# A change to a kernel

A Trainium2 kernel in raw Bass. Each change is traced through the code before it is run; then its result is given, and at the end why.

## The inputs

From the reference program:

~~~python
kernel_name = 'mk_seq_postln_d1_jaxref_r4_5dc73c'
_drawn_inputs = setup_inputs
def setup_inputs(seed: int=0):
    np.random.seed(seed)
    _w = jnp.asarray
    def _L0_attn_setup():
        import jax, jax.numpy as jnp
        import numpy as np
        B, L, D = (8, 1024, 256)
        key = jax.random.key(seed)
        k1, k2, k3, k4, k5 = jax.random.split(key, 5)
        s = 1.0 / np.sqrt(D)
        return {'x': jax.random.normal(k1, (B, L, D), dtype=jnp.float32), 'Wg': jax.random.uniform(k2, (1, D), dtype=jnp.float32, minval=-s, maxval=s), 'bg': jax.random.uniform(k3, (1,), dtype=jnp.float32, minval=-s, maxval=s), 'Wout': jax.random.uniform(k4, (D, D), dtype=jnp.float32, minval=-s, maxval=s), 'bout': jax.random.uniform(k5, (D,), dtype=jnp.float32, minval=-s, maxval=s)}
    _L0_attn_in = _L0_attn_setup()
    def _L0_ffn_setup():
        import jax, jax.numpy as jnp
        import numpy as np
        DIM = 256
        def _reference_tuple_inner(x, W_r, W_k, W_v, mu_r, mu_k):
            B, T, C = x.shape
            x_prev = jnp.concatenate([jnp.zeros((B, 1, C), x.dtype), x[:, :-1, :]], axis=1)
            xr = mu_r * x + (1.0 - mu_r) * x_prev
            xk = mu_k * x + (1.0 - mu_k) * x_prev
            r = jax.nn.sigmoid(jnp.einsum('btc,dc->btd', xr, W_r))
            k = jnp.einsum('btc,dc->btd', xk, W_k)
            k_act = jnp.square(jax.nn.relu(k))
            out = r * jnp.einsum('btc,dc->btd', k_act, W_v)
            new_state = x[:, -1, :]
            return (out, new_state)
        key = jax.random.key(seed)
        ks = jax.random.split(key, 6)
        B, T, C = (8, 512, DIM)
        x = jax.random.normal(ks[0], (B, T, C), dtype=jnp.float32)
        s = 1.0 / np.sqrt(C)
        W_r = jax.random.uniform(ks[1], (C, C), jnp.float32, -s, s)
        W_k = jax.random.uniform(ks[2], (C, C), jnp.float32, -s, s)
        W_v = jax.random.uniform(ks[3], (C, C), jnp.float32, -s, s)
        mu_r = jax.random.uniform(ks[4], (C,), jnp.float32)
        mu_k = jax.random.uniform(ks[5], (C,), jnp.float32)
        return {'x': x, 'W_r': W_r, 'W_k': W_k, 'W_v': W_v, 'mu_r': mu_r, 'mu_k': mu_k}
    _L0_ffn_in = _L0_ffn_setup()
    _d = {'L0_attn_x': _L0_attn_in['x'], 'L0_attn_Wg': _L0_attn_in['Wg'], 'L0_attn_bg': _L0_attn_in['bg'], 'L0_attn_Wout': _L0_attn_in['Wout'], 'L0_attn_bout': _L0_attn_in['bout'], 'L0_ffn_W_r': _L0_ffn_in['W_r'], 'L0_ffn_W_k': _L0_ffn_in['W_k'], 'L0_ffn_W_v': _L0_ffn_in['W_v'], 'L0_ffn_mu_r': _L0_ffn_in['mu_r'], 'L0_ffn_mu_k': _L0_ffn_in['mu_k']}
    _x0 = _d['L0_attn_x']
    _d['L0_attn_x'] = jax.random.normal(jax.random.fold_in(jax.random.key(seed), 1), (2, 2048, 256), dtype=_x0.dtype)
    del _x0
    return _d
def setup_inputs(seed=0):
    import zlib
    import numpy as np
    out = dict(_drawn_inputs(seed))
    spreads = {}
    factors = {'L0_ffn_W_r': 3.084, 'L0_ffn_mu_r': 6.452}
    for name, (base, spread) in spreads.items():
        noise = np.random.default_rng([zlib.crc32(name.encode()), seed]).standard_normal(out[name].shape)
        drawn = base * np.exp(spread * noise) if base else spread * noise
        out[name] = jnp.asarray(drawn.astype(out[name].dtype))
    for name, factor in factors.items():
        out[name] = (out[name] * factor).astype(out[name].dtype)
    return out
~~~

## The kernel

This version passes the check below.

~~~python
from contextlib import ExitStack
import concourse.bass as bass
from concourse import mybir
P = 128
GROUP = 512
TILES = GROUP // P
ALU = mybir.AluOpType
ACT = mybir.ActivationFunctionType
F32 = mybir.dt.float32
F32R = mybir.dt.float32r
EPS = 1e-5
LO_ROW = 32
WARM_UP = (10, 6, 12)
class Step:
    def __init__(self, j, b):
        self.j, self.b = j, b
    def after(self, n=1):
        return Step(self.j + (self.b + n) // 2, (self.b + n) % 2)
    def count(self, each=1, part=None):
        return (self.j * 2 + self.b) * each + (each if part is None else part)
def build(nc, x, Wg, bg, WoutT, bout, WrT, WkT, WvT, mus, out):
    B, T, C = x.shape
    HALVES = C // P
    STEPS = B * T // GROUP
    assert B == 2 and C == 2 * P and T % GROUP == 0 and STEPS >= 6
    x_steps = x.rearrange("b (j k p) c -> b j p k c", p=P, k=TILES)
    out_steps = out.rearrange("b (j k p) c -> b j p k c", p=P, k=TILES)
    def rows(w):
        return w.rearrange("(h p) n -> p h n", p=P)
    with ExitStack() as ctx:
        def sb(name, shape, dtype=F32):
            return ctx.enter_context(nc.sbuf_tensor(name, shape, dtype))
        def psum(name, shape):
            return ctx.enter_context(nc.psum_tensor(name, shape, F32))
        def sem(name):
            return ctx.enter_context(nc.semaphore(name))
        wout = sb("wout", [P, HALVES, C])
        wk = sb("wk", [P, HALVES, C])
        wr = sb("wr", [P, HALVES, C])
        wv = sb("wv", [P, HALVES, C])
        wg_rows = sb("wg_rows", [P, C])
        wout_hi = sb("wout_hi", [P, HALVES, C], F32R)
        wout_lo = sb("wout_lo", [P, HALVES, C], F32R)
        wk_hi = sb("wk_hi", [P, HALVES, C], F32R)
        wk_lo = sb("wk_lo", [P, HALVES, C], F32R)
        wv_hi = sb("wv_hi", [P, HALVES, C], F32R)
        wv_lo = sb("wv_lo", [P, HALVES, C], F32R)
        bout_row = sb("bout_row", [P, C])
        bout_parts = sb("bout_parts", [P, C], F32R)
        bout_hi = sb("bout_hi", [P, C], F32R)
        ones = sb("ones", [P, P], F32R)
        bg_col = sb("bg_col", [P, 1])
        mu = sb("mu", [P, 2, HALVES])
        one_minus_mu = sb("one_minus_mu", [P, 2, HALVES])
        ident = sb("ident", [P, P])
        minus_half = sb("minus_half", [P, TILES])
        minus_one = sb("minus_one", [P, TILES])
        eps = sb("eps", [P, TILES])
        settled_pool = sb("settled_pool", [P, 1])
        settled_dve = sb("settled_dve", [P, 1])
        x_tok = [sb(f"x_tok{b}", [P, TILES, C]) for b in range(2)]
        gated_x = [sb(f"gated_x{b}", [P, TILES, C]) for b in range(2)]
        gate = [sb(f"gate{b}", [P, 3, TILES]) for b in range(2)]
        decay = [sb(f"decay{b}", [P, GROUP]) for b in range(2)]
        hidden = [sb(f"hidden{b}", [P, HALVES, GROUP]) for b in range(2)]
        y_tok = [sb(f"y_tok{b}", [P, TILES, C]) for b in range(2)]
        shifted = [sb(f"shifted{b}", [P, 2, HALVES, GROUP + 1]) for b in range(2)]
        z2 = [sb(f"z2_{b}", [P, TILES, C]) for b in range(2)]
        out_last = sb("out_last", [P, TILES, C])
        out_tok = [sb(f"out_tok{b}", [P, TILES, C]) for b in range(2)]
        dot_terms = sb("dot_terms", [P, 2, TILES, C])
        z1 = sb("z1", [P, TILES, C])
        stats = sb("stats", [P, 2, TILES, 6])
        moments = sb("moments", [P, 2, TILES, 2])
        norm = sb("norm", [P, 2, 4, TILES])
        mixed = sb("mixed", [P, 2, HALVES, GROUP])
        mixed_hi = sb("mixed_hi", [P, HALVES, GROUP], F32R)
        mixed_lo = sb("mixed_lo", [P, HALVES, GROUP], F32R)
        hidden_hi = [sb(f"hidden_hi{b}", [P, HALVES, GROUP], F32R) for b in range(2)]
        hidden_lo = [sb(f"hidden_lo{b}", [P, HALVES, GROUP], F32R) for b in range(2)]
        relu_k = sb("relu_k", [P, HALVES, GROUP])
        k_act = sb("k_act", [P, HALVES, GROUP])
        k_hi = sb("k_hi", [P, HALVES, GROUP], F32R)
        k_lo = sb("k_lo", [P, HALVES, GROUP], F32R)
        r_gate = sb("r_gate", [P, TILES, C])
        rv = sb("rv", [P, TILES, C])
        pair_yT_r = [psum(f"pair_yT_r{h}", [P, GROUP]) for h in range(2)]
        pair_gx_attn = [psum(f"pair_gx_attn{h}", [P, GROUP]) for h in range(2)]
        pair_k_v = [psum(f"pair_k_v{h}", [P, GROUP]) for h in range(2)]
        decay_ps = [psum(f"decay_ps{b}", [P, GROUP]) for b in range(2)]
        s_x = [sem(f"s_x{b}") for b in range(2)]
        s_x_first = [sem(f"s_x_first{h}") for h in range(2)]
        s_gate_w = sem("s_gate_w")
        s_bout = sem("s_bout")
        s_wout = sem("s_wout")
        s_mu = sem("s_mu")
        s_wk = sem("s_wk")
        s_wr = sem("s_wr")
        s_wv = sem("s_wv")
        s_ident = sem("s_ident")
        s_const = sem("s_const")
        s_zeros = sem("s_zeros")
        s_omm = sem("s_omm")
        s_bias_zero = sem("s_bias_zero")
        s_bias_hi = sem("s_bias_hi")
        s_bias = sem("s_bias")
        s_wout_hi = sem("s_wout_hi")
        s_wout_lo = sem("s_wout_lo")
        s_wk_hi = sem("s_wk_hi")
        s_wk_lo = sem("s_wk_lo")
        s_wv_hi = sem("s_wv_hi")
        s_wv_lo = sem("s_wv_lo")
        s_dot = sem("s_dot")
        s_gate = sem("s_gate")
        s_one_minus = sem("s_one_minus")
        s_gx = sem("s_gx")
        s_decay_t = sem("s_decay_t")
        s_gx_t = sem("s_gx_t")
        s_decay = sem("s_decay")
        s_scan = sem("s_scan")
        s_hidden_hi = sem("s_hidden_hi")
        s_hidden_lo = sem("s_hidden_lo")
        s_attn = sem("s_attn")
        s_z1 = sem("s_z1")
        s_st1 = sem("s_st1")
        s_mom1 = sem("s_mom1")
        s_ln1 = sem("s_ln1")
        s_y = sem("s_y")
        s_yT = sem("s_yT")
        s_carry = sem("s_carry")
        s_shift = sem("s_shift")
        s_mix_k = sem("s_mix_k")
        s_mix_r = sem("s_mix_r")
        s_mixed_hi = sem("s_mixed_hi")
        s_mixed_lo = [sem(f"s_mixed_lo{h}") for h in range(2)]
        s_k = sem("s_k")
        s_relu = sem("s_relu")
        s_kact = sem("s_kact")
        s_k_hi = sem("s_k_hi")
        s_k_lo = sem("s_k_lo")
        s_r = sem("s_r")
        s_sig = sem("s_sig")
        s_v = sem("s_v")
        s_rv = sem("s_rv")
        s_z2 = sem("s_z2")
        s_st2 = sem("s_st2")
        s_mom2 = sem("s_mom2")
        s_ln2 = sem("s_ln2")
        s_out = sem("s_out")
        s_last_act = sem("s_last_act")
        s_last_dve = sem("s_last_dve")
        s_last_stored = [sem(f"s_last_stored{h}") for h in range(2)]
        s_stored = [sem(f"s_stored{b}") for b in range(2)]
        def starts(step, before):
            return isinstance(step.j, int) and 2 * step.j + step.b < before
        def all_steps(engine, body):
            body(Step(0, 0), STEPS - 1)
            with engine.Fori(0, STEPS // 2 - 2) as i:
                body(Step(i, 1), 3)
                body(Step(i, 1).after(1), 3)
            for n in range(STEPS - 3, STEPS):
                body(Step(n // 2, n % 2), STEPS - 1 - n)
        LAST = Step(STEPS // 2 - 1, 1)
        def y_banks(to_come):
            return pair_yT_r if to_come else pair_gx_attn
        def k_banks(to_come):
            return pair_k_v if to_come else pair_yT_r
        def r_banks(to_come):
            return pair_yT_r if to_come else pair_gx_attn
        def flat(t):
            return t[:, :, :].rearrange("p k c -> p (k c)")
        def pair(t, h):
            return t[:, 2 * h:2 * h + 2, :].rearrange("p k c -> p (k c)")
        block = ctx.enter_context(nc.Block())
        @block.sync
        def _(sp):
            def load(step):
                if not starts(step, 2):
                    sp.wait_ge(s_z1, step.after(-2).count(2))
                sp.dma_start(x_tok[step.b][:, :, :], x_steps[step.b, step.j]).then_inc(s_x[step.b], 16)
            def store(step):
                sp.wait_ge(s_out, step.count())
                sp.dma_start(out_steps[step.b, step.j], out_tok[step.b][:, :, :]).then_inc(s_stored[step.b], 16)
            def body(step, to_come):
                if to_come >= 3:
                    load(step.after(3))
                if not starts(step, 1):
                    store(step.after(-1))
            for b in range(2):
                sp.sem_inc(s_stored[b], 16)
            for h in range(2):
                sp.dma_start(x_tok[0][:, 2 * h:2 * h + 2, :], x_steps[0, 0][:, 2 * h:2 * h + 2, :]).then_inc(s_x_first[h], 16)
            sp.dma_start(wout[:, :, :], rows(WoutT)).then_inc(s_wout, 16)
            load(Step(0, 1))
            sp.dma_start(wk[:, :, :], rows(WkT)).then_inc(s_wk, 16)
            sp.dma_start(wv[:, :, :], rows(WvT)).then_inc(s_wv, 16)
            sp.dma_start(wr[:, :, :], rows(WrT)).then_inc(s_wr, 16)
            load(Step(1, 0))
            all_steps(sp, body)
            sp.wait_ge(s_last_dve, 1)
            sp.dma_start(out_steps[LAST.b, LAST.j][:, 2:4, :], out_last[:, 2:4, :]).then_inc(s_last_stored[1], 16)
            sp.wait_ge(s_stored[0], 16 * (STEPS // 2 + 1))
            sp.wait_ge(s_stored[1], 16 * (STEPS // 2))
            for h in range(2):
                sp.wait_ge(s_last_stored[h], 16)
        @block.gpsimd
        def _(pool):
            gp = nc.gpsimd
            gp.memset(ident[:, :], 0.0).then_inc(s_const, 1)
            pool.wait_ge(s_const, 1)
            gp.affine_select(out=ident[:, :], in_=ident[:, :], compare_op=ALU.not_equal, fill=1.0, base=0,
                             pattern=[[-1, P]], channel_multiplier=1).then_inc(s_ident, 1)
            for tile, value in ((minus_half, -0.5), (minus_one, -1.0), (eps, EPS)):
                gp.memset(tile[:, :], value).then_inc(s_const, 1)
            pool.wait_ge(s_const, 4)
            def split_mixed(step, h):
                pool.wait_ge(s_mixed_hi, step.count(2, h + 1))
                gp.tensor_tensor(mixed_lo[:, h, :], mixed[:, 0, h, :], mixed_hi[:, h, :].bitcast(F32),
                                 ALU.subtract).then_inc(s_mixed_lo[h], 1)
            def weight_low(w, w_hi, w_lo, s_high, s_low):
                pool.wait_ge(s_high, 1)
                gp.tensor_tensor(flat(w_lo), flat(w), flat(w_hi).bitcast(F32), ALU.subtract).then_inc(s_low, 1)
            def split_hidden(step):
                for h in range(HALVES):
                    pool.wait_ge(s_hidden_hi, step.count(2, h + 1))
                    gp.tensor_tensor(hidden_lo[step.b][:, h, :], hidden[step.b][:, h, :], hidden_hi[step.b][:, h, :].bitcast(F32),
                                     ALU.subtract).then_inc(s_hidden_lo, 1)
            def scale_and_offset(n, s_small, s_moments, step):
                pool.wait_ge(s_moments, step.count())
                gp.tensor_tensor(norm[:, n, 0, :], moments[:, n, :, 1], eps[:, :], ALU.add).then_inc(s_small, 1)
                gp.tensor_tensor(norm[:, n, 1, :], moments[:, n, :, 0], minus_one[:, :], ALU.mult).then_inc(s_small, 1)
                pool.wait_ge(s_small, step.count(4, 2))
                gp.tensor_tensor(norm[:, n, 2, :], norm[:, n, 0, :], minus_half[:, :], ALU.pow).then_inc(s_small, 1)
                pool.wait_ge(s_small, step.count(4, 3))
                gp.tensor_tensor(norm[:, n, 3, :], norm[:, n, 1, :], norm[:, n, 2, :], ALU.mult).then_inc(s_small, 1)
            def residual2(step):
                for h in range(2):
                    pool.wait_ge(s_rv, step.count(2, h + 1))
                    gp.tensor_tensor(pair(z2[step.b], h), pair(rv, h), pair(y_tok[step.b], h), ALU.add).then_inc(s_z2, 1)
            def norm2(step):
                if not starts(step, 2):
                    pool.wait_ge(s_stored[step.b], step.j * 16 + 16)
                pool.wait_ge(s_ln2, step.count(4, 4))
                gp.tensor_tensor(settled_pool[:, :], norm[:, 1, 3, 0:1], norm[:, 1, 2, 0:1], ALU.mult)
                for k in range(TILES):
                    last = gp.tensor_scalar(out_tok[step.b][:, k, :], z2[step.b][:, k, :], norm[:, 1, 2, k:k + 1],
                                            norm[:, 1, 3, k:k + 1], ALU.mult, ALU.add)
                last.then_inc(s_out, 1)
            def body(step, to_come):
                if to_come >= 1:
                    split_mixed(step, 0)
                if not starts(step, 1):
                    residual2(step.after(-1))
                if to_come >= 1:
                    scale_and_offset(0, s_ln1, s_mom1, step.after(1))
                if to_come >= 2:
                    split_hidden(step.after(2))
                if not starts(step, 1):
                    scale_and_offset(1, s_ln2, s_mom2, step.after(-1))
                    norm2(step.after(-1))
            weight_low(wout, wout_hi, wout_lo, s_wout_hi, s_wout_lo)
            weight_low(wk, wk_hi, wk_lo, s_wk_hi, s_wk_lo)
            weight_low(wv, wv_hi, wv_lo, s_wv_hi, s_wv_lo)
            scale_and_offset(0, s_ln1, s_mom1, Step(0, 0))
            all_steps(pool, body)
            scale_and_offset(1, s_ln2, s_mom2, LAST)
        @block.scalar
        def _(act):
            sc = nc.scalar
            sc.preload_act_table(ACT.Sigmoid)
            act.dma_start(wg_rows[:, :], Wg.to_broadcast([P, C])).then_inc(s_gate_w, 16)
            act.dma_start(bg_col[:, :], bg.rearrange("(a n) -> a n", a=1).to_broadcast([P, 1])).then_inc(s_gate_w, 16)
            for row in (0, LO_ROW):
                act.dma_start(bout_row[row:row + 1, :], bout.rearrange("(a n) -> a n", a=1)).then_inc(s_bout, 16)
            act.dma_start(mu[:, :, :], mus).then_inc(s_mu, 16)
            def gates(step):
                b = step.b
                act.wait_ge(s_dot, step.count(4))
                if not starts(step, 2):
                    act.wait_ge(s_decay_t, step.after(-2).count())
                    act.wait_ge(s_gx_t, step.after(-2).count(2))
                sc.activation(gate[b][:, 1, :], gate[b][:, 0, :], ACT.Sigmoid, bias=bg_col[:, 0:1]).then_inc(s_gate, 1)
                act.wait_ge(s_gate, step.count())
                sc.activation(gate[b][:, 2, :], gate[b][:, 1, :], ACT.Identity, scale=-1.0, bias=1.0).then_inc(s_one_minus, 1)
            def gated(step):
                b = step.b
                for k in range(TILES):
                    last = sc.activation(gated_x[b][:, k, :], x_tok[b][:, k, :], ACT.Copy, scale=gate[b][:, 1, k:k + 1])
                last.then_inc(s_gx, 1)
            def copy_decay(step):
                b = step.b
                act.wait_ge(s_decay_t, step.count())
                if not starts(step, 2):
                    act.wait_ge(s_scan, step.after(-2).count(2))
                sc.activation(decay[b][:, :], decay_ps[b][:, :], ACT.Copy).then_inc(s_decay, 1)
            def shift(step, banks):
                b = step.b
                w = shifted[b]
                if not starts(step, 2):
                    act.wait_ge(s_mix_r, step.after(-2).count(2))
                sc.activation(w[:, :, :, 0:1], w[:, :, :, GROUP:GROUP + 1], ACT.Copy).then_inc(s_carry, 1)
                act.wait_ge(s_carry, step.count())
                for h in range(HALVES):
                    act.wait_ge(s_yT, step.count(2, h + 1))
                    for n in range(2):
                        last = sc.activation(w[:, n, h, 1:GROUP + 1], banks[h][:, :], ACT.Copy,
                                             scale=one_minus_mu[:, n, h:h + 1])
                    last.then_inc(s_shift, 1)
            def mixed_high(step, h):
                act.wait_ge(s_mix_k, step.count(2, h + 1))
                sc.activation(mixed_hi[:, h, :], mixed[:, 0, h, :], ACT.Copy).then_inc(s_mixed_hi, 1)
            def weight_high(w, w_hi, s_loaded, s_high):
                act.wait_ge(s_loaded, 16)
                sc.activation(flat(w_hi), flat(w), ACT.Copy).then_inc(s_high, 1)
            def hidden_high(step):
                for h in range(HALVES):
                    act.wait_ge(s_scan, step.count(2, h + 1))
                    sc.activation(hidden_hi[step.b][:, h, :], hidden[step.b][:, h, :], ACT.Copy).then_inc(s_hidden_hi, 1)
            def norm1(step, tiles=range(TILES)):
                act.wait_ge(s_ln1, step.count(4))
                for k in tiles:
                    sc.activation(y_tok[step.b][:, k, :], z1[:, k, :], ACT.Identity, scale=norm[:, 0, 2, k:k + 1],
                                  bias=norm[:, 0, 3, k:k + 1]).then_inc(s_y, 1)
            def relu_squared(step, to_come):
                for h in range(HALVES):
                    act.wait_ge(s_k, step.count(2, h + 1))
                    sc.activation(relu_k[:, h, :], k_banks(to_come)[h][:, :], ACT.Relu).then_inc(s_relu, 1)
                if to_come >= 2:
                    copy_decay(step.after(2))
                for h in range(HALVES):
                    act.wait_ge(s_relu, step.count(2, h + 1))
                    sc.activation(k_act[:, h, :], relu_k[:, h, :], ACT.Square).then_inc(s_kact, 1)
                for h in range(HALVES):
                    act.wait_ge(s_kact, step.count(2, h + 1))
                    sc.activation(k_hi[:, h, :], k_act[:, h, :], ACT.Copy).then_inc(s_k_hi, 1)
            def r_sigmoid(step, banks, h):
                if banks is not pair_yT_r:
                    act.wait_ge(s_rv, step.after(-1).count(2))
                act.wait_ge(s_r, step.count(2, h + 1))
                sc.activation(pair(r_gate, h), banks[h][:, :], ACT.Sigmoid).then_inc(s_sig, 1)
            def body(step, to_come):
                shift(step, y_banks(to_come))
                mixed_high(step, 0)
                if to_come >= 2:
                    gates(step.after(2))
                mixed_high(step, 1)
                if to_come >= 2:
                    gated(step.after(2))
                relu_squared(step, to_come)
                if to_come == 1:
                    norm1(step.after(1), (0, 1))
                if to_come >= 2:
                    hidden_high(step.after(2))
                r_sigmoid(step, r_banks(to_come), 0)
                if to_come >= 2:
                    norm1(step.after(1))
                r_sigmoid(step, r_banks(to_come), 1)
            act.wait_ge(s_gate_w, 32)
            gates(Step(0, 0))
            weight_high(wout, wout_hi, s_wout, s_wout_hi)
            act.wait_ge(s_bout, 16 * 2)
            act.wait_ge(s_bias_zero, 2)
            sc.activation(bout_parts[0:1, :], bout_row[0:1, :], ACT.Copy).then_inc(s_bias, 1)
            sc.activation(bout_hi[LO_ROW:LO_ROW + 1, :], bout_row[LO_ROW:LO_ROW + 1, :], ACT.Copy).then_inc(s_bias_hi, 1)
            copy_decay(Step(0, 0))
            hidden_high(Step(0, 0))
            weight_high(wk, wk_hi, s_wk, s_wk_hi)
            weight_high(wv, wv_hi, s_wv, s_wv_hi)
            gates(Step(0, 1))
            gated(Step(0, 1))
            copy_decay(Step(0, 1))
            hidden_high(Step(0, 1))
            norm1(Step(0, 0), (0, 1))
            act.wait_ge(s_omm, 1)
            act.wait_ge(s_zeros, 4)
            all_steps(act, body)
            act.wait_ge(s_ln2, LAST.count(4))
            for k in (0, 1):
                last = sc.activation(out_last[:, k, :], z2[LAST.b][:, k, :], ACT.Identity,
                                     scale=norm[:, 1, 2, k:k + 1], bias=norm[:, 1, 3, k:k + 1])
            last.then_inc(s_last_act, 1)
            act.wait_ge(s_last_act, 1)
            act.dma_start(out_steps[LAST.b, LAST.j][:, 0:2, :], out_last[:, 0:2, :]).then_inc(s_last_stored[0], 16)
        @block.vector
        def _(dve):
            v = nc.vector
            def gate_dot(step, tiles=range(TILES)):
                b = step.b
                if not starts(step, 1):
                    dve.wait_ge(s_x[b], (step.j + b) * 16)
                if not starts(step, 2):
                    dve.wait_ge(s_gate, step.after(-2).count())
                for k in tiles:
                    if starts(step, 1) and k % 2 == 0:
                        dve.wait_ge(s_x_first[k // 2], 16)
                    v.tensor_tensor_reduce(out=dot_terms[:, b, k, :], in0=x_tok[b][:, k, :], in1=wg_rows[:, :],
                                           scale=1.0, scalar=0.0, op0=ALU.mult, op1=ALU.add,
                                           accum_out=gate[b][:, 0, k:k + 1]).then_inc(s_dot, 1)
            def scan(step):
                b = step.b
                dve.wait_ge(s_decay, step.count())
                if not starts(step, 2):
                    dve.wait_ge(s_scan, step.after(-2).count(2))
                    dve.wait_ge(s_hidden_hi, step.after(-2).count(2))
                    dve.wait_ge(s_hidden_lo, step.after(-2).count(2))
                for h in range(HALVES):
                    dve.wait_ge(s_gx_t, step.count(2, h + 1))
                    v.tensor_tensor_scan(hidden[b][:, h, :], decay[b][:, :], pair_gx_attn[h][:, :],
                                         hidden[b][:, h, GROUP - 1:GROUP], ALU.mult, ALU.add).then_inc(s_scan, 1)
            def residual2(step, h):
                dve.wait_ge(s_rv, step.count(2, h + 1))
                v.tensor_tensor(pair(z2[step.b], h), pair(rv, h), pair(y_tok[step.b], h), ALU.add).then_inc(s_z2, 1)
            def bn_stats(n, z, s_ready, s_st, step, h):
                dve.wait_ge(s_ready, step.count(2, h + 1))
                for k in (2 * h, 2 * h + 1):
                    last = v.bn_stats(stats[:, n, k, :], z[:, k, :])
                last.then_inc(s_st, 1)
            def bn_aggr(n, s_st, s_mom, step):
                dve.wait_ge(s_st, step.count(2))
                v.tensor_copy(settled_dve[:, :], stats[:, n, 0, 0:1])
                for k in range(TILES):
                    last = v.bn_aggr(moments[:, n, k, :], stats[:, n, k, :])
                last.then_inc(s_mom, 1)
            def tile_stats(n, z, s_ready, s_st, s_mom, step):
                for h in range(2):
                    bn_stats(n, z, s_ready, s_st, step, h)
                bn_aggr(n, s_st, s_mom, step)
            def residual1(step, h, banks=pair_gx_attn):
                dve.wait_ge(s_attn, step.count(2, h + 1))
                v.tensor_tensor(pair(z1, h), banks[h][:, :], pair(x_tok[step.b], h), ALU.add).then_inc(s_z1, 1)
            def split_k(step, h):
                dve.wait_ge(s_k_hi, step.count(2, h + 1))
                v.tensor_tensor(k_lo[:, h, :], k_act[:, h, :], k_hi[:, h, :].bitcast(F32), ALU.subtract).then_inc(s_k_lo, 1)
            def mix(step, banks, n, h):
                dve.wait_ge(s_shift, step.count(2, h + 1))
                v.scalar_tensor_tensor(out=mixed[:, n, h, :], in0=banks[h][:, :], scalar=mu[:, n, h:h + 1],
                                       in1=shifted[step.b][:, n, h, 0:GROUP], op0=ALU.mult,
                                       op1=ALU.add).then_inc((s_mix_k, s_mix_r)[n], 1)
            def split_mixed(step, h):
                dve.wait_ge(s_mixed_hi, step.count(2, h + 1))
                v.tensor_tensor(mixed_lo[:, h, :], mixed[:, 0, h, :], mixed_hi[:, h, :].bitcast(F32),
                                ALU.subtract).then_inc(s_mixed_lo[h], 1)
            def norm1(step, tiles):
                dve.wait_ge(s_ln1, step.count(4))
                for k in tiles:
                    v.tensor_scalar(y_tok[step.b][:, k, :], z1[:, k, :], norm[:, 0, 2, k:k + 1], norm[:, 0, 3, k:k + 1],
                                    ALU.mult, ALU.add).then_inc(s_y, 1)
            def gate_v(step, h):
                dve.wait_ge(s_v, step.count(2, h + 1))
                dve.wait_ge(s_sig, step.count(2, h + 1))
                v.tensor_tensor(pair(rv, h), pair_k_v[h][:, :], pair(r_gate, h), ALU.mult).then_inc(s_rv, 1)
            def split_hidden(step):
                b = step.b
                for h in range(HALVES):
                    dve.wait_ge(s_hidden_hi, step.count(2, h + 1))
                    v.tensor_tensor(hidden_lo[b][:, h, :], hidden[b][:, h, :], hidden_hi[b][:, h, :].bitcast(F32),
                                    ALU.subtract).then_inc(s_hidden_lo, 1)
            def body(step, to_come):
                last = to_come == 0
                if not last:
                    for h in range(HALVES):
                        for n in range(2):
                            mix(step, y_banks(to_come), n, h)
                    split_mixed(step, 1)
                    residual1(step.after(1), 0)
                    residual1(step.after(1), 1)
                    tile_stats(0, z1, s_z1, s_st1, s_mom1, step.after(1))
                if to_come >= 2:
                    scan(step.after(2))
                before = step.after(-1)
                if last:
                    bn_stats(1, z2[before.b], s_z2, s_st2, before, 0)
                split_k(step, 0)
                split_k(step, 1)
                if to_come == 1:
                    norm1(step.after(1), (2, 3))
                if last:
                    bn_stats(1, z2[before.b], s_z2, s_st2, before, 1)
                    bn_aggr(1, s_st2, s_mom2, before)
                elif not starts(step, 1):
                    tile_stats(1, z2[before.b], s_z2, s_st2, s_mom2, before)
                if to_come == 1:
                    gate_v(step, 0)
                    mix(step.after(1), y_banks(0), 0, 0)
                    mix(step.after(1), y_banks(0), 0, 1)
                    for h in range(HALVES):
                        split_mixed(step.after(1), h)
                    for h in range(HALVES):
                        mix(step.after(1), y_banks(0), 1, h)
                    gate_v(step, 1)
                elif not last:
                    for h in range(2):
                        gate_v(step, h)
                        if to_come >= 3:
                            gate_dot(step.after(3), (2 * h, 2 * h + 1))
            v.memset(bout_parts[:, :].bitcast(F32), 0.0).then_inc(s_bias_zero, 1)
            v.memset(ones[:, :].bitcast(F32), 1.0).then_inc(s_bias_zero, 1)
            for b in range(2):
                v.memset(hidden[b][:, :, GROUP - 1:GROUP], 0.0).then_inc(s_zeros, 1)
                v.memset(shifted[b][:, :, :, GROUP:GROUP + 1], 0.0).then_inc(s_zeros, 1)
            dve.wait_ge(s_gate_w, 32)
            gate_dot(Step(0, 0))
            dve.wait_ge(s_gate, 1)
            for k in range(TILES):
                last = v.tensor_scalar(gated_x[0][:, k, :], x_tok[0][:, k, :], gate[0][:, 1, k:k + 1], None, ALU.mult)
            last.then_inc(s_gx, 1)
            dve.wait_ge(s_bias_hi, 1)
            v.tensor_tensor(bout_parts[LO_ROW:LO_ROW + 1, :], bout_row[LO_ROW:LO_ROW + 1, :],
                            bout_hi[LO_ROW:LO_ROW + 1, :].bitcast(F32), ALU.subtract).then_inc(s_bias, 1)
            dve.wait_ge(s_zeros, 4)
            scan(Step(0, 0))
            split_hidden(Step(0, 0))
            gate_dot(Step(0, 1))
            dve.wait_ge(s_mu, 16)
            v.tensor_scalar(one_minus_mu[:, :, :], mu[:, :, :], -1.0, 1.0, ALU.mult, ALU.add).then_inc(s_omm, 1)
            for h in range(2):
                residual1(Step(0, 0), h, pair_k_v)
                bn_stats(0, z1, s_z1, s_st1, Step(0, 0), h)
            bn_aggr(0, s_st1, s_mom1, Step(0, 0))
            scan(Step(0, 1))
            norm1(Step(0, 0), (2, 3))
            split_hidden(Step(0, 1))
            gate_dot(Step(1, 0))
            all_steps(dve, body)
            gate_v(LAST, 0)
            residual2(LAST, 0)
            gate_v(LAST, 1)
            bn_stats(1, z2[LAST.b], s_z2, s_st2, LAST, 0)
            residual2(LAST, 1)
            bn_stats(1, z2[LAST.b], s_z2, s_st2, LAST, 1)
            dve.wait_ge(s_ln2, LAST.after(-1).count(4, 2))
            bn_aggr(1, s_st2, s_mom2, LAST)
            dve.wait_ge(s_ln2, LAST.count(4))
            for k in (2, 3):
                last = v.tensor_scalar(out_last[:, k, :], z2[LAST.b][:, k, :], norm[:, 1, 2, k:k + 1],
                                       norm[:, 1, 3, k:k + 1], ALU.mult, ALU.add)
            last.then_inc(s_last_dve, 1)
        @block.tensor
        def _(pe):
            t = nc.tensor
            def transpose_gated(step):
                b = step.b
                pe.wait_ge(s_one_minus, step.count())
                if not starts(step, 2):
                    pe.wait_ge(s_decay, step.after(-2).count())
                for k in range(TILES):
                    last = t.transpose(decay_ps[b][:, k * P:(k + 1) * P],
                                       gate[b][:, 2, k:k + 1].to_broadcast([P, P]), ident[:, :])
                last.then_inc(s_decay_t, 1)
                pe.wait_ge(s_gx, step.count())
                if not starts(step, 2):
                    pe.wait_ge(s_z1, step.after(-1).count(2))
                if not starts(step, 1) and starts(step, 2):
                    pe.wait_ge(s_scan, 2)
                for h in range(HALVES):
                    for k in range(TILES):
                        last = t.transpose(pair_gx_attn[h][:, k * P:(k + 1) * P],
                                           gated_x[b][:, k, h * P:(h + 1) * P], ident[:, :])
                    last.then_inc(s_gx_t, 1)
            def token_product(banks, lhs, w, s_done):
                for h in range(2):
                    for k in (2 * h, 2 * h + 1):
                        for c in range(HALVES):
                            last = t.matmul(banks[h][:, (k % 2) * C:(k % 2 + 1) * C], lhs[:, c, k * P:(k + 1) * P],
                                            w[:, c, :], start=(c == 0), stop=(c == HALVES - 1))
                    last.then_inc(s_done, 1)
            def split_token_product(banks, halves, x_hi, x_lo, w_hi, w_lo, s_lo, lo_count, s_done, bias=False):
                for h in halves:
                    for k in (2 * h, 2 * h + 1):
                        columns = banks[h][:, (k % 2) * C:(k % 2 + 1) * C]
                        if bias:
                            t.matmul(columns, ones[:, :], bout_parts[:, :], start=True, stop=False)
                        for n, (x_part, w_part, c) in enumerate(
                                [(x, w, c) for x, w in ((x_hi, w_lo), (x_hi, w_hi), (x_lo, w_hi)) for c in range(HALVES)]):
                            if k == 0 and n == 2 * HALVES:
                                pe.wait_ge(s_lo, lo_count)
                            last = t.matmul(columns, x_part[:, c, k * P:(k + 1) * P], w_part[:, c, :],
                                            start=(n == 0 and not bias), stop=(n == 3 * HALVES - 1))
                    last.then_inc(s_done, 1)
            def attn(step, banks=pair_gx_attn):
                pe.wait_ge(s_hidden_hi, step.count(2))
                split_token_product(banks, range(2), hidden_hi[step.b], hidden_lo[step.b], wout_hi, wout_lo,
                                    s_hidden_lo, step.count(2), s_attn, bias=True)
            def transpose_y(step, banks):
                pe.wait_ge(s_y, step.count(4))
                for h in range(HALVES):
                    if banks is pair_yT_r and not starts(step, 1):
                        pe.wait_ge(s_sig, step.after(-1).count(2, h + 1))
                    for k in range(TILES):
                        last = t.transpose(banks[h][:, k * P:(k + 1) * P],
                                           y_tok[step.b][:, k, h * P:(h + 1) * P], ident[:, :])
                    last.then_inc(s_yT, 1)
            def k_product(step, banks):
                if starts(step, 1):
                    pe.wait_ge(s_wk_hi, 1)
                    pe.wait_ge(s_wk_lo, 1)
                elif banks is pair_yT_r:
                    pe.wait_ge(s_sig, step.after(-1).count(2))
                else:
                    pe.wait_ge(s_rv, step.after(-1).count(2))
                for c in range(HALVES):
                    pe.wait_ge(s_mixed_hi, step.count(2, c + 1))
                    for h in range(HALVES):
                        for w_part in (wk_lo, wk_hi):
                            t.matmul(banks[h][:, :], w_part[:, c, h * P:(h + 1) * P], mixed_hi[:, c, :],
                                     start=(c == 0 and w_part is wk_lo), stop=False)
                for c in range(HALVES):
                    pe.wait_ge(s_mixed_lo[c], step.count())
                for h in range(HALVES):
                    for c in range(HALVES):
                        last = t.matmul(banks[h][:, :], wk_hi[:, c, h * P:(h + 1) * P], mixed_lo[:, c, :],
                                        start=False, stop=(c == HALVES - 1))
                    last.then_inc(s_k, 1)
            def r_product(step, banks):
                if starts(step, 1):
                    pe.wait_ge(s_wr, 16)
                pe.wait_ge(s_mix_r, step.count(2))
                token_product(banks, mixed[:, 1], wr, s_r)
            def v_product(step, last, halves=range(2)):
                if starts(step, 1):
                    pe.wait_ge(s_wv_hi, 1)
                    pe.wait_ge(s_wv_lo, 1)
                if last:
                    pe.wait_ge(s_rv, step.after(-1).count(2))
                pe.wait_ge(s_k_hi, step.count(2))
                split_token_product(pair_k_v, halves, k_hi, k_lo, wv_hi, wv_lo, s_k_lo, step.count(2), s_v)
            def body(step, to_come):
                if to_come >= 1:
                    transpose_y(step, pair_yT_r)
                    attn(step.after(1))
                k_product(step, k_banks(to_come))
                if to_come >= 2:
                    transpose_gated(step.after(2))
                r_product(step, r_banks(to_come))
                if to_come == 1:
                    v_product(step, False, (0,))
                    transpose_y(step.after(1), y_banks(0))
                    v_product(step, False, (1,))
                else:
                    v_product(step, to_come == 0)
            def keep_warm(n):
                for _ in range(n):
                    t.matmul(pair_yT_r[0][:, 0:P], ident[:, :], ident[:, :], start=True, stop=True)
            pe.wait_ge(s_ident, 1)
            keep_warm(WARM_UP[0])
            transpose_gated(Step(0, 0))
            keep_warm(WARM_UP[1])
            pe.wait_ge(s_wout_hi, 1)
            pe.wait_ge(s_wout_lo, 1)
            pe.wait_ge(s_bias, 2)
            attn(Step(0, 0), pair_k_v)
            transpose_gated(Step(0, 1))
            keep_warm(WARM_UP[2])
            all_steps(pe, body)
def kernel(L0_attn_x, L0_attn_Wg, L0_attn_bg, L0_attn_Wout, L0_attn_bout, L0_ffn_W_r, L0_ffn_W_k, L0_ffn_W_v,
           L0_ffn_mu_r, L0_ffn_mu_k):
    import numpy as np
    import concourse.bacc as bacc
    from concourse.bass_utils import run_bass_kernel_spmd
    nc = bacc.Bacc("TRN2", target_bir_lowering=False, num_devices=1)
    arrays = {
        "x": L0_attn_x, "Wg": L0_attn_Wg, "bg": L0_attn_bg, "WoutT": np.transpose(L0_attn_Wout), "bout": L0_attn_bout,
        "WrT": np.transpose(L0_ffn_W_r), "WkT": np.transpose(L0_ffn_W_k), "WvT": np.transpose(L0_ffn_W_v),
        "mus": np.transpose(np.stack([L0_ffn_mu_k, L0_ffn_mu_r]).reshape(2, -1, P), (2, 0, 1)),
    }
    arrays = {n: np.ascontiguousarray(a) for n, a in arrays.items()}
    ins = [nc.dram_tensor(n, a.shape, mybir.dt.from_np(a.dtype), kind="ExternalInput").ap() for n, a in arrays.items()]
    out = nc.dram_tensor("out", arrays["x"].shape, F32, kind="ExternalOutput").ap()
    build(nc, *ins, out)
    ran = run_bass_kernel_spmd(nc, [arrays], core_ids=[0])
    return ran.results[0]["out"]
~~~

## The check

Each version is built for the chip and then run in the instruction-level simulator with its race detector on. The run must end, and the outputs must be finite and agree with the reference within bounds. A version can fail by a data race, a semaphore race, a deadlock, NaN or inf, wrong values, a read of memory that it has not written, or a refusal by the build. The simulator fills memory that was never written with NaN and refuses most reads of bytes that still belong to an earlier tile.

## Change 1, to the kernel above

~~~diff
--- before.py
+++ after.py
@@ -47,7 +47,6 @@
         wv_lo = sb("wv_lo", [P, HALVES, C], F32R)
         bout_row = sb("bout_row", [P, C])
         bout_parts = sb("bout_parts", [P, C], F32R)
-        bout_hi = sb("bout_hi", [P, C], F32R)
         ones = sb("ones", [P, P], F32R)
         bg_col = sb("bg_col", [P, 1])
         mu = sb("mu", [P, 2, HALVES])
@@ -102,8 +101,8 @@
         s_zeros = sem("s_zeros")
         s_omm = sem("s_omm")
         s_bias_zero = sem("s_bias_zero")
-        s_bias_hi = sem("s_bias_hi")
         s_bias = sem("s_bias")
+        s_ones = sem("s_ones")
         s_wout_hi = sem("s_wout_hi")
         s_wout_lo = sem("s_wout_lo")
         s_wk_hi = sem("s_wk_hi")
@@ -147,6 +146,11 @@
         s_mom2 = sem("s_mom2")
         s_ln2 = sem("s_ln2")
         s_out = sem("s_out")
+        s_first_gate = [sem("s_first_gate"), s_gate]
+        s_first_one_minus = [sem("s_first_one_minus"), s_one_minus]
+        s_first_gx = [sem("s_first_gx"), s_gx]
+        s_first_decay_t = [sem("s_first_decay_t"), s_decay_t]
+        s_first_decay = [sem("s_first_decay"), s_decay]
         s_last_act = sem("s_last_act")
         s_last_dve = sem("s_last_dve")
         s_last_stored = [sem(f"s_last_stored{h}") for h in range(2)]
@@ -167,6 +171,8 @@
             return pair_k_v if to_come else pair_yT_r
         def r_banks(to_come):
             return pair_yT_r if to_come else pair_gx_attn
+        def half_tokens(part):
+            return slice(part * GROUP // 2, (part + 1) * GROUP // 2)
         def flat(t):
             return t[:, :, :].rearrange("p k c -> p (k c)")
         def pair(t, h):
@@ -270,6 +276,7 @@
             sc.preload_act_table(ACT.Sigmoid)
             act.dma_start(wg_rows[:, :], Wg.to_broadcast([P, C])).then_inc(s_gate_w, 16)
             act.dma_start(bg_col[:, :], bg.rearrange("(a n) -> a n", a=1).to_broadcast([P, 1])).then_inc(s_gate_w, 16)
+            act.wait_ge(s_bias_zero, 1)
             for row in (0, LO_ROW):
                 act.dma_start(bout_row[row:row + 1, :], bout.rearrange("(a n) -> a n", a=1)).then_inc(s_bout, 16)
             act.dma_start(mu[:, :, :], mus).then_inc(s_mu, 16)
@@ -355,15 +362,31 @@
                 if to_come >= 2:
                     norm1(step.after(1))
                 r_sigmoid(step, r_banks(to_come), 1)
+            def first_gates(part):
+                act.wait_ge(s_dot, 2 * (part + 1))
+                tiles = slice(2 * part, 2 * part + 2)
+                sc.activation(gate[0][:, 1, tiles], gate[0][:, 0, tiles], ACT.Sigmoid, bias=bg_col[:, 0:1]).then_inc(s_first_gate[part], 1)
+                act.wait_ge(s_first_gate[part], 1)
+                sc.activation(gate[0][:, 2, tiles], gate[0][:, 1, tiles], ACT.Identity, scale=-1.0,
+                              bias=1.0).then_inc(s_first_one_minus[part], 1)
+            def first_copy_decay(part):
+                act.wait_ge(s_first_decay_t[part], 1)
+                sc.activation(decay[0][:, half_tokens(part)], decay_ps[part][:, half_tokens(part)],
+                              ACT.Copy).then_inc(s_first_decay[part], 1)
+            def first_hidden_high(part):
+                act.wait_ge(s_scan, part + 1)
+                sc.activation(hidden_hi[0][:, :, half_tokens(part)], hidden[0][:, :, half_tokens(part)],
+                              ACT.Copy).then_inc(s_hidden_hi, 1)
             act.wait_ge(s_gate_w, 32)
-            gates(Step(0, 0))
+            first_gates(0)
+            first_gates(1)
+            act.wait_ge(s_bout, 16 * 2)
+            sc.activation(bout_parts[:, :], bout_row[:, :], ACT.Copy).then_inc(s_bias, 1)
+            first_copy_decay(0)
             weight_high(wout, wout_hi, s_wout, s_wout_hi)
-            act.wait_ge(s_bout, 16 * 2)
-            act.wait_ge(s_bias_zero, 2)
-            sc.activation(bout_parts[0:1, :], bout_row[0:1, :], ACT.Copy).then_inc(s_bias, 1)
-            sc.activation(bout_hi[LO_ROW:LO_ROW + 1, :], bout_row[LO_ROW:LO_ROW + 1, :], ACT.Copy).then_inc(s_bias_hi, 1)
-            copy_decay(Step(0, 0))
-            hidden_high(Step(0, 0))
+            first_copy_decay(1)
+            first_hidden_high(0)
+            first_hidden_high(1)
             weight_high(wk, wk_hi, s_wk, s_wk_hi)
             weight_high(wv, wv_hi, s_wv, s_wv_hi)
             gates(Step(0, 1))
@@ -493,23 +516,41 @@
                         gate_v(step, h)
                         if to_come >= 3:
                             gate_dot(step.after(3), (2 * h, 2 * h + 1))
-            v.memset(bout_parts[:, :].bitcast(F32), 0.0).then_inc(s_bias_zero, 1)
-            v.memset(ones[:, :].bitcast(F32), 1.0).then_inc(s_bias_zero, 1)
+            v.memset(bout_row[:, :], 0.0).then_inc(s_bias_zero, 1)
+            v.memset(ones[:, :].bitcast(F32), 1.0).then_inc(s_ones, 1)
             for b in range(2):
                 v.memset(hidden[b][:, :, GROUP - 1:GROUP], 0.0).then_inc(s_zeros, 1)
                 v.memset(shifted[b][:, :, :, GROUP:GROUP + 1], 0.0).then_inc(s_zeros, 1)
             dve.wait_ge(s_gate_w, 32)
-            gate_dot(Step(0, 0))
-            dve.wait_ge(s_gate, 1)
-            for k in range(TILES):
-                last = v.tensor_scalar(gated_x[0][:, k, :], x_tok[0][:, k, :], gate[0][:, 1, k:k + 1], None, ALU.mult)
-            last.then_inc(s_gx, 1)
-            dve.wait_ge(s_bias_hi, 1)
-            v.tensor_tensor(bout_parts[LO_ROW:LO_ROW + 1, :], bout_row[LO_ROW:LO_ROW + 1, :],
-                            bout_hi[LO_ROW:LO_ROW + 1, :].bitcast(F32), ALU.subtract).then_inc(s_bias, 1)
+            for part in range(2):
+                gate_dot(Step(0, 0), (2 * part, 2 * part + 1))
+            for part in range(2):
+                dve.wait_ge(s_first_gate[part], 1)
+                for k in (2 * part, 2 * part + 1):
+                    last = v.tensor_scalar(gated_x[0][:, k, :], x_tok[0][:, k, :], gate[0][:, 1, k:k + 1], None, ALU.mult)
+                last.then_inc(s_first_gx[part], 1)
             dve.wait_ge(s_zeros, 4)
-            scan(Step(0, 0))
-            split_hidden(Step(0, 0))
+            for part in range(2):
+                tokens = half_tokens(part)
+                dve.wait_ge(s_first_decay[part], 1)
+                dve.wait_ge(s_gx_t, part + 1)
+                if part == 1:
+                    dve.wait_ge(s_scan, 1)
+                for h in range(HALVES):
+                    last = v.tensor_tensor_scan(hidden[0][:, h, tokens], decay[0][:, tokens],
+                                                pair_gx_attn[part][:, half_tokens(h)],
+                                                hidden[0][:, h, (tokens.start - 1) % GROUP:(tokens.start - 1) % GROUP + 1],
+                                                ALU.mult, ALU.add)
+                last.then_inc(s_scan, 1)
+            dve.wait_ge(s_bias, 1)
+            low = slice(LO_ROW, LO_ROW + 1)
+            v.tensor_tensor(bout_parts[low, :], bout_row[low, :], bout_parts[low, :].bitcast(F32),
+                            ALU.subtract).then_inc(s_bias, 1)
+            for part in range(2):
+                tokens = half_tokens(part)
+                dve.wait_ge(s_hidden_hi, part + 1)
+                v.tensor_tensor(hidden_lo[0][:, :, tokens], hidden[0][:, :, tokens], hidden_hi[0][:, :, tokens].bitcast(F32),
+                                ALU.subtract).then_inc(s_hidden_lo, 1)
             gate_dot(Step(0, 1))
             dve.wait_ge(s_mu, 16)
             v.tensor_scalar(one_minus_mu[:, :, :], mu[:, :, :], -1.0, 1.0, ALU.mult, ALU.add).then_inc(s_omm, 1)
@@ -543,6 +584,8 @@
                 pe.wait_ge(s_one_minus, step.count())
                 if not starts(step, 2):
                     pe.wait_ge(s_decay, step.after(-2).count())
+                if not starts(step, 1) and starts(step, 2):
+                    pe.wait_ge(s_decay, 1)
                 for k in range(TILES):
                     last = t.transpose(decay_ps[b][:, k * P:(k + 1) * P],
                                        gate[b][:, 2, k:k + 1].to_broadcast([P, P]), ident[:, :])
@@ -557,6 +600,18 @@
                         last = t.transpose(pair_gx_attn[h][:, k * P:(k + 1) * P],
                                            gated_x[b][:, k, h * P:(h + 1) * P], ident[:, :])
                     last.then_inc(s_gx_t, 1)
+            def first_transpose_gated(part):
+                pe.wait_ge(s_first_one_minus[part], 1)
+                for k in (2 * part, 2 * part + 1):
+                    last = t.transpose(decay_ps[part][:, k * P:(k + 1) * P],
+                                       gate[0][:, 2, k:k + 1].to_broadcast([P, P]), ident[:, :])
+                last.then_inc(s_first_decay_t[part], 1)
+                pe.wait_ge(s_first_gx[part], 1)
+                for h in range(HALVES):
+                    for k in range(2):
+                        last = t.transpose(pair_gx_attn[part][:, (2 * h + k) * P:(2 * h + k + 1) * P],
+                                           gated_x[0][:, 2 * part + k, h * P:(h + 1) * P], ident[:, :])
+                last.then_inc(s_gx_t, 1)
             def token_product(banks, lhs, w, s_done):
                 for h in range(2):
                     for k in (2 * h, 2 * h + 1):
@@ -572,7 +627,7 @@
                             t.matmul(columns, ones[:, :], bout_parts[:, :], start=True, stop=False)
                         for n, (x_part, w_part, c) in enumerate(
                                 [(x, w, c) for x, w in ((x_hi, w_lo), (x_hi, w_hi), (x_lo, w_hi)) for c in range(HALVES)]):
-                            if k == 0 and n == 2 * HALVES:
+                            if k == 2 * h and n == 2 * HALVES:
                                 pe.wait_ge(s_lo, lo_count)
                             last = t.matmul(columns, x_part[:, c, k * P:(k + 1) * P], w_part[:, c, :],
                                             start=(n == 0 and not bias), stop=(n == 3 * HALVES - 1))
@@ -581,6 +636,10 @@
                 pe.wait_ge(s_hidden_hi, step.count(2))
                 split_token_product(banks, range(2), hidden_hi[step.b], hidden_lo[step.b], wout_hi, wout_lo,
                                     s_hidden_lo, step.count(2), s_attn, bias=True)
+            def first_attn(part):
+                pe.wait_ge(s_hidden_hi, part + 1)
+                split_token_product(pair_k_v, (part,), hidden_hi[0], hidden_lo[0], wout_hi, wout_lo,
+                                    s_hidden_lo, part + 1, s_attn, bias=True)
             def transpose_y(step, banks):
                 pe.wait_ge(s_y, step.count(4))
                 for h in range(HALVES):
@@ -643,12 +702,15 @@
                     t.matmul(pair_yT_r[0][:, 0:P], ident[:, :], ident[:, :], start=True, stop=True)
             pe.wait_ge(s_ident, 1)
             keep_warm(WARM_UP[0])
-            transpose_gated(Step(0, 0))
+            first_transpose_gated(0)
+            first_transpose_gated(1)
             keep_warm(WARM_UP[1])
             pe.wait_ge(s_wout_hi, 1)
             pe.wait_ge(s_wout_lo, 1)
+            pe.wait_ge(s_ones, 1)
             pe.wait_ge(s_bias, 2)
-            attn(Step(0, 0), pair_k_v)
+            first_attn(0)
+            first_attn(1)
             transpose_gated(Step(0, 1))
             keep_warm(WARM_UP[2])
             all_steps(pe, body)
~~~

### Trace

1. Hunks in order.
   - `bout_hi` (SBUF) and `s_bias_hi` go. `s_ones` and five `s_first_*` semaphores come in; each pair's second entry is the old semaphore (`s_gate`, `s_one_minus`, `s_gx`, `s_decay_t`, `s_decay`).
   - `half_tokens(part)` gives a slice of 256 columns.
   - ACT: a wait on `s_bias_zero` before the `bout_row` DMAs; step 0's gates, decay copy and hidden rounding in two parts; one full-tile copy of `bout_row` to `bout_parts`.
   - DVE: memset of `bout_row` instead of `bout_parts`; `ones` signals `s_ones`; step 0's gating, scan and low split in parts; the low bias row in place.
   - PE: a `s_decay` wait in `transpose_gated`; `first_transpose_gated`, `first_attn`; the low wait at `k == 2 * h`; a wait on `s_ones`.

2. Space and semaphores. SBUF shrinks by 1 KiB per partition. There were about 68 semaphores and now there are five more, against the 256 on the core, of which some are reserved. `half_tokens(0)` is `slice(0, 256)` and `half_tokens(1)` is `slice(256, 512)`, since `part * GROUP // 2` multiplies first.

3. Bias path. DVE's first instruction is `v.memset(bout_row[:, :], 0.0).then_inc(s_bias_zero, 1)`. ACT waits for 1, then its DMAs write rows 0 and 32. Can the memset wipe a loaded row? The wait precedes the DMAs, so it cannot. ACT then waits `s_bout` 32 and copies all 128 rows: rows 0 and 32 hold the rounded bias, the others 0. DVE waits `s_bias` 1 and writes `bout_parts[low]` as `bout_row - bout_parts`, in place, element by element, both inputs starting at partition 32. Row 32 becomes the remainder. With `ones` everywhere, the matmul sums rows 0 and 32, as before. Every byte of `bout_parts` is written through its F32R view, so the low-precision operand is properly produced.

4. Can `s_bias` be met by the wrong increment? ACT makes it 1; DVE's increment follows its own wait for 1, so PE's wait for 2 covers both. `ones` used to be covered through ACT's `s_bias_zero` 2; now `pe.wait_ge(s_ones, 1)` stands before the first matmul that reads it.

5. Gates. `gate_dot(Step(0, 0), (0, 1))` waits `s_x_first[0]`, tiles 2 and 3 wait `s_x_first[1]`; `s_dot` goes to 2, then 4. `first_gates(0)` waits 2 and touches `gate[0][:, :, 0:2]`; `first_gates(1)` waits 4 and touches columns 2:4. ACT's second activation reads the first's output after `act.wait_ge(s_first_gate[part], 1)`. DVE's `gated_x` for tiles 0, 1 waits `s_first_gate[0]`, for 2, 3 waits `s_gate` 1. What one of ACT, DVE and PE writes here while another touches the same tensor is in different columns.

6. PE layout for step 0. Part 0: `decay_ps[0]` columns 0:256; part 1: `decay_ps[1]` columns 256:512. ACT reads `decay_ps[part][:, half_tokens(part)]`, the same columns. For gated x, column block `2h + k` of `pair_gx_attn[part]` gets tile `2*part + k`, half `h`. Is the scan reading the right half? It takes `pair_gx_attn[part][:, half_tokens(h)]`, blocks `2h` and `2h+1`: tokens of this part, half `h`. Correct. PE fills bank [1] while DVE reads [0], and likewise for `decay_ps` with ACT, so the bank rule of the Trainium skill's PSUM page is kept.

7. Scan initial values. Part 0: `(0 - 1) % 512` = 511, the memset column, after `s_zeros` 4. Part 1: `(256 - 1) % 512` = 255, written by part 0. The VectorE page says that the drain does not make a same-engine read after write safe. `if part == 1: dve.wait_ge(s_scan, 1)` orders it; `s_scan` is incremented on the second scan of part 0, and VectorE is strict FIFO. Part 0 reads column 511 before part 1 writes it, behind the same wait.

8. Hidden halves. `first_hidden_high(0)` waits `s_scan` 1 and reads `hidden[0][:, :, 0:256]` while DVE may be writing `hidden[0][:, h, 256:512]`. Do these overlap? Elements 0:256 and 512:768 against 256:512 and 768:1024: interleaved but disjoint. Only a detector that bounded whole ranges would object; no printed line shows one. DVE's low split waits `s_hidden_hi` part + 1, which itself follows the scan.

9. `first_attn(0)` waits `s_hidden_hi` 1, multiplies tiles 0, 1 into `pair_k_v[0]`, and at k = 0, n = 4 waits `s_hidden_lo` 1. `first_attn(1)` has h = 1; under the old test `k == 0` it would have had no low wait, but `k == 2 * h` gives k = 2 and waits 2. For the other callers the second wait repeats a count already met. `s_attn` ends at 2, one increment per bank, which `residual1` expects.

10. Totals after step 0: `s_gate` 1, `s_one_minus` 1, `s_gx` 1, `s_decay_t` 1, `s_decay` 1, `s_gx_t` 2, `s_scan` 2, `s_hidden_hi` 2, `s_hidden_lo` 2, `s_dot` 4. All equal the old totals, so `gates(Step(0, 1))` waiting `s_gate` 2 and `scan(Step(0, 1))` waiting `s_decay` 2 and `s_gx_t` 3 and 4 stay right.

11. Reuse of `decay_ps[1]`. `transpose_gated(Step(0, 1))` writes it, and `first_copy_decay(1)` reads it. Is that ordered? The new condition `not starts(step, 1) and starts(step, 2)` holds for Step(0, 1) and waits `s_decay` 1, which is that copy's own increment. For Step(1, 0) on `decay_ps[0]` the old wait is for `s_decay` 1; the part 0 copy is earlier on ACT's FIFO. In the `Fori` steps `starts` is false, so nothing is added. `pair_gx_attn` reuse keeps `s_scan` 2.

12. Reuse of other step 0 buffers: `gates(Step(1, 0))` waits `s_decay_t` 1 and `s_gx_t` 2, the second completed after all of PE's part 0 and part 1 reads. `gate_dot(Step(1, 0))` waits `s_gate` 1, the part 1 sigmoid, which is after part 0's. `copy_decay(Step(1, 0))` waits `s_scan` 2.

13. Deadlock. ACT: gates need DVE's dots; the bias copy needs DMAs and DVE's first memset; `first_copy_decay(0)` needs PE's part 0 transposes, which need `s_ident` and `s_first_one_minus[0]`. PE's gated part needs DVE's `s_first_gx`, which needs only gates. DVE's scan 0 needs copy 0 and `s_gx_t` 1; scan 1 needs copy 1, which ACT reaches after `weight_high(wout)`, fed by a DMA. `first_hidden_high` comes after both copies. DVE's `s_bias` wait is met earlier by ACT. Pool's `weight_low` follows `s_wout_hi`. No cycle closes.

14. Weighing. No fault was found. The riskiest new access is PE's write of `decay_ps[1]` for Step(0, 1) against ACT's step 0 read, closed by `pe.wait_ge(s_decay, 1)`; next is the second scan's read of column 255, closed by `dve.wait_ge(s_scan, 1)`. What remains is how the detector treats the interleaved halves of step 8. The forecast is a pass.

Verdict before the run: it passes the check (chance of passing: 91 in 100).

### Result

The version passed the check.

## Why change 1 passed

A near version failed with a data race:

~~~text
RaceCondition: Single-core race (core 0)
READ(gated_x1) without proper synchronization with prior op WRITE(gated_x1) which is Activation instruction #20, but this READ is only synchronized with Activation instructions through #19.
Prior Instruction I-435 : ACT Activation out=[dt.float32@gated_x1_set:[[1024, 128], [1, 256]]] in=[dt.float32@x_tok1_set:[[1024, 128], [1, 256]], 0, dt.float32@gate1_set+4:[[12, 128], [1, 1]], 0] func=ActivationFunctionType.Copy 
[cut]
~~~

From that version to this one:

~~~diff
--- before.py
+++ after.py
@@ -149,4 +149,5 @@
         s_first_gate = [sem("s_first_gate"), s_gate]
         s_first_one_minus = [sem("s_first_one_minus"), s_one_minus]
+        s_first_gx = [sem("s_first_gx"), s_gx]
         s_first_decay_t = [sem("s_first_decay_t"), s_decay_t]
         s_first_decay = [sem("s_first_decay"), s_decay]
@@ -527,6 +528,6 @@
                 dve.wait_ge(s_first_gate[part], 1)
                 for k in (2 * part, 2 * part + 1):
-                    v.tensor_scalar(gated_x[0][:, k, :], x_tok[0][:, k, :], gate[0][:, 1, k:k + 1], None,
-                                    ALU.mult).then_inc(s_gx, 1)
+                    last = v.tensor_scalar(gated_x[0][:, k, :], x_tok[0][:, k, :], gate[0][:, 1, k:k + 1], None, ALU.mult)
+                last.then_inc(s_first_gx[part], 1)
             dve.wait_ge(s_zeros, 4)
             for part in range(2):
@@ -606,5 +607,5 @@
                                        gate[0][:, 2, k:k + 1].to_broadcast([P, P]), ident[:, :])
                 last.then_inc(s_first_decay_t[part], 1)
-                pe.wait_ge(s_gx, 2 * (part + 1))
+                pe.wait_ge(s_first_gx[part], 1)
                 for h in range(HALVES):
                     for k in range(2):
~~~

Two producers feed `s_gx`: VectorE for step 0, then ScalarE's `gated` for each later step. `transpose_gated(Step(0, 1))` does `pe.wait_ge(s_gx, step.count())`, a wait for 2, before it reads `gated_x[1]`. Step 0 must therefore leave exactly 1 there. The list `s_first_gx = [sem("s_first_gx"), s_gx]` with `last.then_inc(s_first_gx[part], 1)` does that: part 0 signals its own semaphore, part 1 raises `s_gx` to 1, and only ScalarE's increment after its fourth tile makes 2.

The near version incremented `s_gx` after each of four tiles, and `pe.wait_ge(s_gx, 2 * (part + 1))` suited those counts. It left `s_gx` at 4, so the wait for 2 was already met. The message fits: the read of `gated_x1` is unordered with I-435, the ScalarE Copy of that tensor's first tile, and covered only through Activation #19. That #19 is the `gate[b][:, 2, :]` write behind `s_one_minus` is likely; the message does not name it.

The rule comes from the code: `count()` assumes one increment per step. The race itself comes from the message.

The trace in hindsight. The forecast was right. Step 10 decided it: it puts `s_gx` at 1 after step 0, equal to the old total, although it names only the waits on `s_gate`, `s_decay` and `s_gx_t`, not the wait on `s_gx` for 2 that the near version broke. Recounted: 68 semaphores before and five more net, 1 KiB of SBUF freed, step 0 totals of 4 for `s_dot`, 2 for `s_scan` and 2 for `s_hidden_hi`. Step 14 ranked `decay_ps[1]` and column 255 as the riskiest accesses; the near run shows `gated_x[1]` deserved that place too. The pass settles the doubt left open in step 8: the detector accepted the interleaved, disjoint halves of `hidden[0]`. It settles nothing about the chip.

To carry over. When a first step is split into parts that signal more often, total each shared semaphore at the end of that step and compare it with what the next step's counted wait expects; a surplus lets that wait pass before its own producer has run.
